# A change to a kernel

A Trainium2 kernel in raw Bass. Each change is traced through the code before it is run; then its result is given, and at the end why.

## The inputs

From the reference program:

~~~python
kernel_name = 'mk_vit_tower_postln_d1_tok_img768_r4_eac02f'
~~~

The reference program's inputs, by name, type and shape:

~~~text
x: float32 [16, 96, 96, 3]
L0_tok_W: float32 [768, 192]
L0_tok_b: float32 [192]
L0_attn_w_qkv: float32 [2304, 192]
L0_attn_w_out: float32 [192, 768]
L0_attn_b_out: float32 [192]
L0_attn_scale: float32 [12]
L0_ffn_Wr: float32 [192, 8]
L0_ffn_br: float32 [8]
L0_ffn_Wgu: float32 [8, 192, 384]
L0_ffn_bgu: float32 [8, 384]
L0_ffn_Wd: float32 [8, 192, 192]
L0_ffn_bd: float32 [8, 192]
~~~

## The kernel

This version passes the check below. Parts that the changes do not touch are left out, as marked.

~~~python
import math
import concourse.bass as bass
from concourse import mybir
from contextlib import ExitStack
D = 192
DA, DB = 128, 64
PD, NC = 768, 6
B, SEQ = 16, 36
T = B * SEQ
TH = T // 2
H, DH = 12, 64
NP = H // 2
E, FI = 8, 192
NPAIR = E // 2
NT = 3 * NPAIR
IMG = 3
GRP = IMG * SEQ
SIZES = [GRP] * (B // IMG) + [SEQ * (B % IMG)] * (B % IMG > 0)
OFFS = [GRP * g for g in range(len(SIZES))]
NG = len(SIZES)
NU = 2 * NG
BANK = 512
HB = 3
LN_EPS, NORM_EPS = 1e-5, 1e-8
ALPHA, LIMIT = 1.702, 7.0
MASKED = -2.0 ** 126
C_TOKB, C_BOUT, C_SCALE, C_BR, C_BGU, C_IOTA, C_WR, C_BD = 0, 2, 4, 10, 18, 42, 50, 66
C_SMALL = C_BD + D
TD = 96
NACT = 6
XW = T + D
def vit_layer(nc, xw, w_qkv_a, w_qkv_b, w_out, w_gu_a, w_gu_b, w_down, small, out):
    f32, f32r, bf16, u32 = mybir.dt.float32, mybir.dt.float32r, mybir.dt.bfloat16, mybir.dt.uint32
    ALU = mybir.AluOpType
    ACT = mybir.ActivationFunctionType
    X = mybir.AxisListType.X
    ctx = ExitStack()
    with ctx:
        def sb(name, shape, dt=f32):
            return ctx.enter_context(nc.sbuf_tensor(name, shape, dt))
        def sem(name):
            return ctx.enter_context(nc.semaphore(name))
        def f(ap):
            return ap.bitcast(f32)
# ... lines 45 to 58 left out
        V = sb("V", [128, NG, PD])
        Pr = sb("Pr", [128, 2, 6 * GRP])
        PT = sb("PT", [128, 2, 6 * GRP])
        oT = sb("oT", [128, 2, NP, GRP])
        h1 = sb("h1", [128, 2, 256])
        h1T = sb("h1T", [128, 2, T])
        w2T = sb("w2T", [40, T], f32r)
        glu = sb("glu", [128, 4, TH])
        upw = sb("upw", [128, 4, TH])
        acts = sb("acts", [128, NACT, TH])
        zT = sb("zT", [128, 2, TH])
        res = sb("res", [128, 6, D])
        ident = sb("ident", [128, 128])
        fold = sb("fold", [128, 128])
        minus_r = sb("minus_r", [128, 128], f32r)
        onehot_f = sb("onehot_f", [40, E * 128])
        onehot = sb("onehot", [40, E * 128], f32r)
        bd_hi = sb("bd_hi", [40, D], f32r)
        bd_lo = sb("bd_lo", [40, D], f32r)
        filler = sb("filler", [128, BANK], bf16)
        mask_lf = sb("mask_lf", [128, GRP])
        mask_rf = sb("mask_rf", [128, HB * GRP])
        mask_l = sb("mask_l", [128, GRP], bf16)
        mask_r = sb("mask_r", [128, HB * GRP], bf16)
        inv_scale = sb("inv_scale", [128, NP])
        bup1 = sb("bup1", [128, NT])
        half = sb("half", [128, 1])
# ... lines 86 to 90 left out
        mv = sb("mv", [128, 2])
        var_e = sb("var_e", [128, 1])
        rstd = sb("rstd", [128, 1])
# ... lines 94 to 99 left out
        ps = ctx.enter_context(nc.psum_tensor("ps", [128, 8, BANK], f32))
        def halves(bank):
            return ps[:, bank:bank + 2, 0:TH]
        def two(ap):
            return ap.rearrange("p (a n) -> p a n", a=2)
        s_x = [sem(f"s_x{i}") for i in range(NC)]
        s_wq = [sem(f"s_wq{i}") for i in range(6)]
        s_wg = [sem(f"s_wg{i}") for i in range(NPAIR)]
        s_wd = [sem(f"s_wd{i}") for i in range(2)]
        (s_small, s_wo, s_dup, s_out) = [sem(n) for n in ("s_small", "s_wo", "s_dup", "s_out")]
        (s_filler, s_fill, s_sel, s_const, s_smprep, s_bdhi, s_tok, s_hta, s_htd, s_hb,
         s_qk, s_sq, s_raw, s_ss, s_fold, s_rt1, s_eps, s_rec, s_r, s_v, s_vev, s_qn, s_kn0, s_kn,
         s_s, s_mx, s_sub, s_e, s_sum, s_rinv, s_p, s_pt, s_ptev, s_pv, s_oev, s_op,
         s_st, s_mv, s_ve, s_rstd, s_h1, s_ht, s_h1T, s_lgm, s_lg, s_top, s_gap, s_ti, s_idx, s_egap,
         s_rs, s_p1, s_sel0, s_sel1, s_w2, s_wt, s_whi, s_wlo,
         s_gm, s_um, s_bm, s_g, s_glu, s_u, s_b, s_act, s_dn, s_z, s_zt,
         s_zst, s_zmv, s_zve, s_zrstd, s_res) = [
            sem(n) for n in (
                "s_filler s_fill s_sel s_const s_smprep s_bdhi s_tok s_hta s_htd s_hb "
                "s_qk s_sq s_raw s_ss s_fold s_rt1 s_eps s_rec s_r s_v s_vev s_qn s_kn0 s_kn "
                "s_s s_mx s_sub s_e s_sum s_rinv s_p s_pt s_ptev s_pv s_oev s_op "
                "s_st s_mv s_ve s_rstd s_h1 s_ht s_h1T s_lgm s_lg s_top s_gap s_ti s_idx s_egap "
                "s_rs s_p1 s_sel0 s_sel1 s_w2 s_wt s_whi s_wlo "
                "s_gm s_um s_bm s_g s_glu s_u s_b s_act s_dn s_z s_zt "
                "s_zst s_zmv s_zve s_zrstd s_res").split()]
        uses = [("qk", m) for m in range(10)] + [("sum", 0), ("qk", 10), ("qk", 11), ("v", 0), ("v", 1), ("sum", 1)]
        uses += [("v", g) for g in range(2, NG)]
        slot = {use: 2 * (n % 4) for n, use in enumerate(uses)}
        def slot_read(use):
            n = uses.index(use)
            if n < 4:
                return None
            kind, j = uses[n - 4]
            return {"qk": s_raw, "sum": s_rt1, "v": s_vev}[kind], j + 1
        def s_bank(u):
            return 2 * (u % 2)
        O_BANK, W_COL = 6, HB * GRP
        L_BANK, HT_COL, LG_COL = 7, D, D + 2 * GRP
        ACC = 6
        def place(n):
            return n if n < Z0_AT else n + 1
        Z0_AT = NT + 4
        def e_bank(n):
            return 3 * (place(n) % 2)
        def z_bank(a):
            return 3 * ((Z0_AT if a == 0 else 2 * NT + 1) % 2)
        block = ctx.enter_context(nc.Block())
        @block.sync
        def _(sp):
            for c in range(NC):
                sp.dma_start(xs[:, c], xw[c]).then_inc(s_x[c], 16)
                if c == 0:
                    sp.dma_start(sm[:, :], small).then_inc(s_small, 16)
            for s in range(3):
                sp.dma_start(wqa[:, s], w_qkv_a[s]).then_inc(s_wq[2 * s], 16)
                sp.dma_start(wqb[0:64, s], w_qkv_b[s]).then_inc(s_wq[2 * s + 1], 16)
                sp.dma_start(wqb[64:128, s], w_qkv_b[s]).then_inc(s_wq[2 * s + 1], 16)
            sp.wait_ge(s_hta, 2)
            sp.dma_start(hT[64:128, 1, 0:TH], hT[0:64, 1, 0:TH]).then_inc(s_dup, 16)
            sp.wait_ge(s_htd, 2)
            sp.dma_start(hT[0:64, 1, TH:T], hT[64:128, 1, TH:T]).then_inc(s_dup, 16)
            sp.dma_start(wout[:, :, :], w_out).then_inc(s_wo, 16)
            for s in range(NPAIR):
                sp.dma_start(wga[:, s], w_gu_a[s]).then_inc(s_wg[s], 16)
                sp.dma_start(wgb[:, s], w_gu_b[s]).then_inc(s_wg[s], 16)
            for s in range(2):
                sp.dma_start(wd[:, 6 * s:6 * s + 6], w_down[s]).then_inc(s_wd[s], 16)
            for j in range(6):
                sp.wait_ge(s_res, j + 1)
                sp.dma_start(out[TD * j:TD * j + TD, :], res[0:TD, j, :]).then_inc(s_out, 16)
            sp.wait_ge(s_out, 16 * 6)
        @block.gpsimd
        def _(pool):
            nc.gpsimd.memset(filler[:, :], 0.0).then_inc(s_filler, 1)
            for t, value in ((ident[:, :], 0.0), (fold[:, :], 0.0), (onehot_f[:, :], 0.0), (mask_lf[:, :], 0.0),
                             (half[:, :], -0.5), (euler[:, :], math.e), (w2[:, :], 0.0), (mask_rf[:, :], MASKED)):
                nc.gpsimd.memset(t, value).then_inc(s_fill, 1)
            pool.wait_ge(s_fill, 8)
            def fill(ap, base, pattern, value, n):
                pool.wait_ge(s_sel, n)
                nc.gpsimd.affine_select(out=ap, in_=ap, compare_op=ALU.not_equal, fill=value, base=base,
                                        pattern=pattern, channel_multiplier=1).then_inc(s_sel, 1)
            nc.gpsimd.affine_select(out=ident[:, :], in_=ident[:, :], compare_op=ALU.not_equal, fill=1.0, base=0,
                                    pattern=[[-1, 128]], channel_multiplier=1).then_inc(s_sel, 1)
            fold3 = fold[:, :].rearrange("p (a n) -> p a n", a=2)
            fill(fold3, 0, [[0, 2], [-1, 64]], 1.0, 1)
            fill(fold3, -64, [[0, 2], [-1, 64]], 1.0, 2)
            fill(mask_lf[:, :].rearrange("p (a n) -> p a n", a=IMG), 0, [[-1, IMG], [0, SEQ]], 1.0, 3)
            fill(mask_rf[:, :].rearrange("p (h a n) -> p h a n", h=HB, a=IMG), 0, [[0, HB], [-1, IMG], [0, SEQ]], 0.0, 4)
            onehot3 = onehot_f[:, :].rearrange("p (e n) -> p e n", e=E)
            fill(onehot3, 0, [[-1, E], [0, 128]], 1.0, 5)
            fill(onehot3, -32, [[-1, E], [0, 128]], 1.0, 6)
            for m in (1, 2, 3, 4, 5, 7, 8, 9, 10, 11):
                t = m // NP
                pool.wait_ge(s_sq, m + 1)
                if m % NP > 1:
                    pool.wait_ge(s_ss, m - 1 - t)
                nc.gpsimd.tensor_tensor(ss[:, t], ss[:, t], sq[:, m % 3], ALU.add).then_inc(s_ss, 1)
            def k_norm(g):
                n, o = SIZES[g], OFFS[g]
                kk = qk[:, NP:2 * NP, o:o + n]
                if g == 1:
                    pool.wait_ge(s_r, 2)
                    pool.wait_ge(s_raw, 12)
                nc.gpsimd.tensor_tensor(kk, kk, rnorm[:, 1:2, o:o + n].to_broadcast([128, NP, n]),
                                        ALU.mult).then_inc(s_kn, 1)
            def probs(u):
                n = SIZES[u // 2]
                pool.wait_ge(s_rinv, u + 1)
                pp = Pr[0:n, u % 2, 0:6 * n].rearrange("p (h j) -> p h j", h=6)
                nc.gpsimd.tensor_tensor(pp, pp, rinv[0:n, u % 2, :].unsqueeze(2).to_broadcast([n, 6, n]),
                                        ALU.mult).then_inc(s_p, 1)
            def root(g, n, ve, done):
                pool.wait_ge(ve, g + 1)
                nc.gpsimd.tensor_tensor(rstd[0:n, :], var_e[0:n, :], half[0:n, :], ALU.pow).then_inc(done, 1)
            def gap_exp(g):
                n = SIZES[g]
                pool.wait_ge(s_gap, g + 1)
                nc.gpsimd.tensor_tensor(rt[0:n, 3:4], euler[0:n, :], rt[0:n, 2:3], ALU.pow).then_inc(s_egap, 1)
            k_norm(1)
            for k in range(0, 18):
                if k < NU:
                    probs(k)
                if k >= 3 and k % 2 == 1 and k // 2 - 1 < NG:
                    root(k // 2 - 1, SIZES[k // 2 - 1], s_ve, s_rstd)
                if k % 2 == 0 and 2 + k // 2 < NG:
                    k_norm(2 + k // 2)
                if k >= 4 and k % 2 == 0 and k // 2 - 2 < NG:
                    gap_exp(k // 2 - 2)
            for j in range(6):
                root(j, TD, s_zve, s_zrstd)
        @block.scalar
        def _(act):
            act.wait_ge(s_small, 16)
            nc.scalar.activation(bd_hi[:, :], sm[0:40, C_BD:C_SMALL], ACT.Copy).then_inc(s_bdhi, 1)
            act.wait_ge(s_tok, 1)
            nc.scalar.activation(hT[:, 0, 0:TH], ps[:, 4, 0:TH], ACT.Identity,
                                 bias=sm[:, C_TOKB:C_TOKB + 1]).then_inc(s_hta, 1)
            act.wait_ge(s_tok, 3)
            nc.scalar.activation(hT[0:64, 1, 0:TH], ps[0:64, 6, 0:TH], ACT.Identity,
                                 bias=sm[0:64, C_TOKB + 1:C_TOKB + 2]).then_inc(s_hta, 1)
            def square(m):
                act.wait_ge(s_qk, m + 1)
                if m % NP >= 4:
                    act.wait_ge(s_ss, m - 3 - m // NP)
                elif m >= NP and m % NP >= 1:
                    act.wait_ge(s_ss, 5)
                dst = ss[:, m // NP] if m % NP == 0 else sq[:, m % 3]
                nc.scalar.activation(two(dst), halves(slot["qk", m]), ACT.Square).then_inc(s_sq, 1)
            def root1(t):
                act.wait_ge(s_fold, t + 1)
                nc.scalar.activation(two(rnorm[:, t]), halves(slot["sum", t]), ACT.Sqrt).then_inc(s_rt1, 1)
            def root2(t):
                act.wait_ge(s_rec, t + 1)
                nc.scalar.activation(rnorm[:, t], rnorm[:, t], ACT.Sqrt).then_inc(s_r, 1)
            def h_bias(t):
                if t == 0:
                    act.wait_ge(s_hta, 2)
                    act.wait_ge(s_htd, 2)
                    act.wait_ge(s_dup, 32)
                nc.scalar.activation(hb[:, t], hT[:, t], ACT.Identity,
                                     bias=sm[:, C_BOUT + t:C_BOUT + t + 1]).then_inc(s_hb, 1)
            def v_evac(g):
                n = SIZES[g]
                act.wait_ge(s_v, g + 1)
                nc.scalar.activation(V[0:n, g].rearrange("p (a n) -> p a n", a=2),
                                     ps[0:n, slot["v", g]:slot["v", g] + 2, 0:PD // 2], ACT.Copy).then_inc(s_vev, 1)
            for m in range(10):
                square(m)
# ... lines 269 to 278 left out
            for g in range(2, NG):
                v_evac(g)
            def exps(u):
                n = SIZES[u // 2]
                act.wait_ge(s_sub, u + 1)
                if u >= 2:
                    act.wait_ge(s_pt, u - 1)
                b = s_bank(u)
                nc.scalar.activation(Pr[0:n, u % 2, 0:6 * n].rearrange("p (b n) -> p b n", b=2),
                                     ps[0:n, b:b + 2, 0:HB * n], ACT.Exp).then_inc(s_e, 1)
            def pt_evac(u):
                n = SIZES[u // 2]
                act.wait_ge(s_pt, u + 1)
                if u >= 2:
                    act.wait_ge(s_pv, u - 1)
                nc.scalar.activation(PT[0:n, u % 2, 0:6 * n].rearrange("p (b n) -> p b n", b=2),
                                     ps[0:n, 4:6, 0:HB * n], ACT.Copy).then_inc(s_ptev, 1)
            def o_evac(u):
                g, j = divmod(u, 2)
                n = SIZES[g]
                act.wait_ge(s_pv, u + 1)
                if g >= 2:
                    act.wait_ge(s_op, g - 1)
                nc.scalar.activation(oT[:, g % 2, 3 * j:3 * j + 3, 0:n],
                                     ps[:, O_BANK, 0:HB * n].rearrange("p (m n) -> p m n", m=3), ACT.Copy)\
                    .then_inc(s_oev, 1)
            def h1_evac(g):
                n, o = SIZES[g], OFFS[g]
                act.wait_ge(s_ht, g + 1)
                nc.scalar.activation(h1T[:, 0:2, o:o + n],
                                     ps[:, L_BANK, HT_COL:HT_COL + 2 * n].rearrange("p (k n) -> p k n", k=2),
                                     ACT.Copy).then_inc(s_h1T, 1)
            def w_hi(g):
                n, o = SIZES[g], OFFS[g]
                act.wait_ge(s_wt, g + 1)
                nc.scalar.activation(w2T[:, o:o + n], ps[0:40, O_BANK, W_COL:W_COL + n], ACT.Copy).then_inc(s_whi, 1)
            def expert(n):
                act.wait_ge(s_g, n + 1)
                nc.scalar.activation(glu[:, n % 4], glu[:, n % 4], ACT.Gelu_apprx_sigmoid).then_inc(s_glu, 1)
            for k in range(0, 20):
                if 2 <= k < NU + 2:
                    o_evac(k - 2)
                if k >= 4 and k % 2 == 0 and k // 2 - 2 < NG:
                    h1_evac(k // 2 - 2)
                if k < NU:
                    exps(k)
                if 1 <= k < NU + 1:
                    pt_evac(k - 1)
                if k >= 5 and k % 2 == 1 and k // 2 - 2 < NG:
                    w_hi(k // 2 - 2)
            for n in range(2 * NT):
                expert(n)
        @block.vector
        def _(dve):
            dve.wait_ge(s_small, 16)
            nc.vector.reciprocal(inv_scale[:, :], sm[:, C_SCALE:C_SCALE + NP]).then_inc(s_smprep, 1)
            nc.vector.tensor_scalar_add(bup1[:, :], sm[:, C_BGU:C_BGU + 2 * NT].rearrange(
                "p (s u k) -> p s u k", s=NPAIR, u=2)[:, :, 1], 1.0).then_inc(s_smprep, 1)
            dve.wait_ge(s_bdhi, 1)
            nc.vector.tensor_tensor(bd_lo[:, :], sm[0:40, C_BD:C_SMALL], f(bd_hi[:, :]),
                                    ALU.subtract).then_inc(s_smprep, 1)
            dve.wait_ge(s_sel, 7)
            nc.vector.tensor_scalar(minus_r[:, :], ident[:, :], -1.0, None, ALU.mult)
            nc.vector.tensor_copy(onehot[:, :], onehot_f[:, :])
            nc.vector.tensor_copy(mask_l[:, :], mask_lf[:, :])
# ... lines 344 to 351 left out
            def raw(m):
                dve.wait_ge(s_sq, m + 1)
                if m < NP:
                    nc.vector.tensor_scalar(two(qk[:, m]), halves(slot["qk", m]), inv_scale[:, m:m + 1], None,
                                            ALU.mult).then_inc(s_raw, 1)
                else:
                    nc.vector.tensor_copy(two(qk[:, m]), halves(slot["qk", m])).then_inc(s_raw, 1)
            def reciprocal(t):
                dve.wait_ge(s_rt1, t + 1)
                nc.vector.tensor_scalar_add(rnorm[:, t], rnorm[:, t], NORM_EPS).then_inc(s_eps, 1)
                dve.wait_ge(s_eps, t + 1)
                nc.vector.reciprocal(rnorm[:, t], rnorm[:, t]).then_inc(s_rec, 1)
            def q_norm(g):
                n, o = SIZES[g], OFFS[g]
                qq = qk[:, 0:NP, o:o + n]
                if g == 0:
                    dve.wait_ge(s_r, 1)
                    dve.wait_ge(s_raw, NP)
                nc.vector.tensor_tensor(qq, qq, rnorm[:, 0:1, o:o + n].to_broadcast([128, NP, n]),
                                        ALU.mult).then_inc(s_qn, 1)
            def first_k():
                kk = qk[:, NP:2 * NP, 0:GRP]
                dve.wait_ge(s_r, 2)
                dve.wait_ge(s_raw, 12)
                nc.vector.tensor_tensor(kk, kk, rnorm[:, 1:2, 0:GRP].to_broadcast([128, NP, GRP]),
                                        ALU.mult).then_inc(s_kn0, 1)
            dve.wait_ge(s_smprep, 3)
            for m in range(11):
# ... lines 380 to 385 left out
            first_k()
            def row_max(u):
                n = SIZES[u // 2]
                dve.wait_ge(s_s, u + 1)
                if u >= 2:
                    dve.wait_ge(s_sub, u - 1)
                b = s_bank(u)
                nc.vector.reduce_max(mx_r[0:n, u % 2, :].rearrange("p (b h) -> p b h", b=2),
                                     ps[0:n, b:b + 2, 0:HB * n].rearrange("p b (h j) -> p b h j", h=HB),
                                     X).then_inc(s_mx, 1)
            def sum_recip(u):
                n = SIZES[u // 2]
                dve.wait_ge(s_e, u + 1)
                nc.vector.reduce_sum(psum_e[0:n, u % 2, :], Pr[0:n, u % 2, 0:6 * n].rearrange("p (h j) -> p h j", h=6),
                                     X).then_inc(s_sum, 1)
                dve.wait_ge(s_sum, u + 1)
                if u >= 2:
                    dve.wait_ge(s_p, u - 1)
                nc.vector.reciprocal(rinv[0:n, u % 2, :], psum_e[0:n, u % 2, :]).then_inc(s_rinv, 1)
            def statistics(g, src, st_done, mv_done, ve_done):
                n = src.shape[0]
                nc.vector.bn_stats(stats[0:n, :], src).then_inc(st_done, 1)
                dve.wait_ge(st_done, g + 1)
                nc.vector.bn_aggr(mv[0:n, :], stats[0:n, :]).then_inc(mv_done, 1)
                dve.wait_ge(mv_done, g + 1)
                nc.vector.tensor_scalar_add(var_e[0:n, :], mv[0:n, 1:2], LN_EPS).then_inc(ve_done, 1)
            def ln1_stats(g):
                n = SIZES[g]
                dve.wait_ge(s_op, g + 1)
                if g >= 1:
                    dve.wait_ge(s_h1, g)
                statistics(g, ps[0:n, L_BANK, 0:D], s_st, s_mv, s_ve)
            def ln1(g):
                n = SIZES[g]
                dve.wait_ge(s_rstd, g + 1)
                if g >= 2:
                    dve.wait_ge(s_ht, g - 1)
                nc.vector.tensor_scalar(h1[0:n, g % 2, 0:D], ps[0:n, L_BANK, 0:D], mv[0:n, 0:1], rstd[0:n, 0:1],
                                        ALU.subtract, ALU.mult).then_inc(s_h1, 1)
            def router_top(g):
                n = SIZES[g]
                dve.wait_ge(s_lgm, g + 1)
                nc.vector.tensor_tensor(lg[0:n, :], ps[0:n, L_BANK, LG_COL:LG_COL + 8], sm[0:n, C_BR:C_BR + 8],
                                        ALU.add).then_inc(s_lg, 1)
                dve.wait_ge(s_lg, g + 1)
                nc.vector.max(top[0:n, :], lg[0:n, :]).then_inc(s_top, 1)
                dve.wait_ge(s_top, g + 1)
                nc.vector.tensor_tensor(rt[0:n, 2:3], top[0:n, 1:2], top[0:n, 0:1], ALU.subtract).then_inc(s_gap, 1)
                nc.vector.max_index(top_i[0:n, :], top[0:n, :], lg[0:n, :]).then_inc(s_ti, 1)
                dve.wait_ge(s_ti, g + 1)
                nc.vector.tensor_copy(rt[0:n, 0:2], top_i[0:n, 0:2]).then_inc(s_idx, 1)
            def router_weights(g):
                n = SIZES[g]
                iota = sm[0:n, C_IOTA:C_IOTA + 8]
                dve.wait_ge(s_egap, g + 1)
                nc.vector.tensor_scalar_add(rt[0:n, 6:7], rt[0:n, 3:4], 1.0).then_inc(s_rs, 1)
                dve.wait_ge(s_idx, g + 1)
                nc.vector.tensor_scalar(sel[0:n, 0], iota, rt[0:n, 1:2], rt[0:n, 3:4], ALU.is_equal,
                                        ALU.mult).then_inc(s_sel0, 1)
                dve.wait_ge(s_rs, g + 1)
                nc.vector.reciprocal(rt[0:n, 4:5], rt[0:n, 6:7]).then_inc(s_p1, 1)
                dve.wait_ge(s_sel0, g + 1)
                nc.vector.scalar_tensor_tensor(out=sel[0:n, 1], in0=iota, scalar=rt[0:n, 0:1], in1=sel[0:n, 0],
                                               op0=ALU.is_equal, op1=ALU.add).then_inc(s_sel1, 1)
                dve.wait_ge(s_sel1, g + 1)
                dve.wait_ge(s_p1, g + 1)
                if g >= 1:
                    dve.wait_ge(s_wt, g)
                nc.vector.tensor_scalar(w2[0:n, :].rearrange("p (a e) -> p a e", a=2)[:, :, 0:8],
                                        sel[0:n, 1:2, :].to_broadcast([n, 2, 8]), rt[0:n, 4:5], None,
                                        ALU.mult).then_inc(s_w2, 1)
            def w_lo(g):
                n, o = SIZES[g], OFFS[g]
                dve.wait_ge(s_whi, g + 1)
                nc.vector.tensor_tensor(w2T[32:40, o:o + n], ps[32:40, O_BANK, W_COL:W_COL + n],
                                        f(w2T[32:40, o:o + n]), ALU.subtract).then_inc(s_wlo, 1)
            def expert_in(n):
                c = n % NT
                s, k = divmod(c, 3)
                cg = C_BGU + 6 * s + k
                b = e_bank(n)
                dve.wait_ge(s_gm, n + 1)
                if n >= 4:
                    dve.wait_ge(s_act, n - 3)
                nc.vector.tensor_scalar(glu[:, n % 4], ps[:, b, 0:TH], sm[:, cg:cg + 1], LIMIT,
                                        ALU.add, ALU.min).then_inc(s_g, 1)
                dve.wait_ge(s_um, n + 1)
                nc.vector.tensor_scalar(upw[:, n % 4], ps[:, b + 1, 0:TH], bup1[:, c:c + 1], LIMIT + 1,
                                        ALU.add, ALU.min).then_inc(s_u, 1)
                if n >= 1:
                    expert_act(n - 1)
                dve.wait_ge(s_bm, n + 1)
                dve.wait_ge(s_u, n + 1)
                nc.vector.scalar_tensor_tensor(out=upw[:, n % 4], in0=upw[:, n % 4], scalar=1.0 - LIMIT,
                                               in1=ps[:, b + 2, 0:TH], op0=ALU.max, op1=ALU.mult).then_inc(s_b, 1)
            def expert_act(n):
                dve.wait_ge(s_glu, n + 1)
                dve.wait_ge(s_b, n + 1)
                if n >= NACT:
                    dve.wait_ge(s_dn, n - NACT + 1)
                nc.vector.tensor_tensor(acts[:, n % NACT], upw[:, n % 4], glu[:, n % 4], ALU.mult).then_inc(s_act, 1)
            def z_sum(a):
                cols = slice(TH * a, TH * a + TH)
                dve.wait_ge(s_dn, NT * (a + 1))
                if a == 1:
                    dve.wait_ge(s_zt, 1)
                nc.vector.tensor_tensor(zT[:, 0], ps[:, ACC, 0:TH], h1T[:, 0, cols], ALU.add).then_inc(s_z, 1)
                nc.vector.scalar_tensor_tensor(out=zT[:, 1], in0=h1T[:, 1, cols], scalar=0.5, in1=ps[:, ACC + 1, 0:TH],
                                               op0=ALU.mult, op1=ALU.add).then_inc(s_z, 1)
            def ln2(j):
                a, i = divmod(j, 3)
                tile = ps[0:TD, z_bank(a) + i // 2, D * (i % 2):D * (i % 2) + D]
                dve.wait_ge(s_zt, a + 1)
                if j >= 1:
                    dve.wait_ge(s_res, j)
                statistics(j, tile, s_zst, s_zmv, s_zve)
                dve.wait_ge(s_zrstd, j + 1)
                nc.vector.tensor_scalar(res[0:TD, j, :], tile, mv[0:TD, 0:1], rstd[0:TD, 0:1],
                                        ALU.subtract, ALU.mult).then_inc(s_res, 1)
            for k in range(0, 20):
                if k < NU:
                    row_max(k)
                if k >= 3 and k % 2 == 1 and k // 2 - 1 < NG:
                    ln1_stats(k // 2 - 1)
                if k >= 4 and k % 2 == 0 and k // 2 - 2 < NG:
                    router_top(k // 2 - 2)
                if k < NU:
                    sum_recip(k)
                if k >= 3 and k % 2 == 1 and k // 2 - 1 < NG:
                    ln1(k // 2 - 1)
                if k >= 5 and k % 2 == 1 and k // 2 - 2 < NG:
                    w_lo(k // 2 - 2)
                if k >= 4 and k % 2 == 0 and k // 2 - 2 < NG:
                    router_weights(k // 2 - 2)
                if k % 2 == 0 and 2 + k // 2 < NG:
                    q_norm(2 + k // 2)
            for n in range(2 * NT):
                expert_in(n)
                if n == NT + 2:
                    z_sum(0)
                if n == NT + 4:
                    for j in range(3):
                        ln2(j)
            expert_act(2 * NT - 1)
            z_sum(1)
            for j in range(3, 6):
                ln2(j)
        @block.tensor
        def _(pe):
            mm = nc.tensor.matmul
            def keep_warm(n):
                for _ in range(n):
                    mm(ps[:, 3, :], filler[:, 0:128], filler[:, :], start=True, stop=True)
            pe.wait_ge(s_filler, 1)
            keep_warm(14)
            for c in range(NC):
                pe.wait_ge(s_x[c], 16)
                first, last = c == 0, c == NC - 1
                for a in range(2):
# ... lines 545 to 552 left out
            def qk_unit(m):
# ... lines 554 to 560 left out
                for a in range(2):
                    if m == 0:
                        pe.wait_ge(s_htd if a else s_hta, 1)
                    mm(ps[:, b + a, 0:TH], wqa[:, s, cols], hT[:, 0, TH * a:TH * a + TH], start=True, stop=False)
                if p == 0:
                    pe.wait_ge(s_wq[2 * s + 1], 32)
                for a in range(2):
                    if m == 0:
                        pe.wait_ge(s_htd if a else s_hta, 2)
                    r = slice(64 * a, 64 * a + 64)
                    last = mm(ps[:, b + a, 0:TH], wqb[r, s, cols], hT[r, 1, TH * a:TH * a + TH], start=False, stop=True)
# ... lines 572 to 606 left out
            for g in range(2, NG):
                v_proj(g)
            def scores(u):
                g, j = divmod(u, 2)
                n, o = SIZES[g], OFFS[g]
                b = s_bank(u)
                if u == 0:
                    pe.wait_ge(s_const, 1)
                if u < 2:
                    pe.wait_ge(s_vev, u + 3)
                else:
                    pe.wait_ge(s_e, u - 1)
                for i in range(2):
                    mm(ps[0:n, b + i, 0:HB * n], mask_l[:, 0:n],
                       mask_r[:, :].rearrange("p (h j) -> p h j", h=HB)[:, :, 0:n], start=True, stop=False,
                       skip_group_check=True)
                pe.wait_ge(s_qn, g + 1)
                if g == 0:
                    pe.wait_ge(s_kn0, 1)
                else:
                    pe.wait_ge(s_kn, g)
                for m in range(3):
                    for i in range(2):
                        r = slice(64 * i, 64 * i + 64)
                        last = mm(ps[0:n, b + i, m * n:(m + 1) * n], qk[r, 3 * j + m, o:o + n],
                                  qk[r, NP + 3 * j + m, o:o + n], start=False, stop=False, skip_group_check=True)
                last.then_inc(s_s, 1)
            def subtract_max(u):
                n = SIZES[u // 2]
                b = s_bank(u)
                pe.wait_ge(s_mx, u + 1)
                for i in range(2):
                    last = mm(ps[0:n, b + i, 0:HB * n], minus_r[0:n, 0:n],
                              mx_r[0:n, u % 2, HB * i:HB * i + HB].unsqueeze(2).to_broadcast([n, HB, n]),
                              start=False, stop=True, skip_group_check=True)
                last.then_inc(s_sub, 1)
            def p_transpose(u):
                n = SIZES[u // 2]
                if u == 0:
                    pe.wait_ge(s_vev, NG - 1)
                else:
                    pe.wait_ge(s_ptev, u)
                pe.wait_ge(s_p, u + 1)
                for i in range(2):
                    for m in range(3):
                        last = nc.tensor.transpose(ps[0:n, 4 + i, m * n:(m + 1) * n],
                                                   Pr[0:n, u % 2, (3 * i + m) * n:(3 * i + m + 1) * n], ident[0:n, 0:n])
                last.then_inc(s_pt, 1)
            def weighted(u):
                g, j = divmod(u, 2)
                n = SIZES[g]
                pe.wait_ge(s_ptev, u + 1)
                if u == 0:
                    pe.wait_ge(s_vev, NG)
                else:
                    pe.wait_ge(s_oev, u)
                if u >= 4 and u % 2 == 0:
                    pe.wait_ge(s_wlo, u // 2 - 1)
                for m in range(3):
                    for i in range(2):
                        c = 128 * (3 * j + m) + 64 * i
                        last = mm(ps[64 * i:64 * i + 64, O_BANK, m * n:(m + 1) * n], V[0:n, g, c:c + 64],
                                  PT[0:n, u % 2, (3 * i + m) * n:(3 * i + m + 1) * n], start=True, stop=True)
                last.then_inc(s_pv, 1)
            def project(g):
                n, o = SIZES[g], OFFS[g]
                pe.wait_ge(s_oev, 2 * g + 2)
                if g == 0:
                    pe.wait_ge(s_wo, 16)
                    pe.wait_ge(s_hb, 2)
                else:
                    pe.wait_ge(s_h1, g)
                    pe.wait_ge(s_h1T, g)
                    pe.wait_ge(s_lg, g)
                tok = slice(o, o + n)
                for m in range(NP):
                    mm(ps[0:n, L_BANK, 0:D], oT[:, g % 2, m, 0:n], wout[:, m, :], start=(m == 0), stop=False,
                       skip_group_check=True)
                mm(ps[0:n, L_BANK, 0:DA], hb[:, 0, tok], ident[:, :], start=False, stop=False, skip_group_check=True)
                mm(ps[0:n, L_BANK, DA:D], hb[0:64, 1, tok], ident[0:64, 0:DB], start=False, stop=True,
                   skip_group_check=True).then_inc(s_op, 1)
            def h1_transpose(g):
                n = SIZES[g]
                pe.wait_ge(s_h1, g + 1)
                nc.tensor.transpose(ps[:, L_BANK, HT_COL:HT_COL + n], h1[0:n, g % 2, 0:DA], ident[0:n, 0:n])
                for i in range(2):
                    last = mm(ps[64 * i:64 * i + 64, L_BANK, HT_COL + n:HT_COL + 2 * n], h1[0:n, g % 2, DA:D],
                              ident[0:n, 0:n], start=True, stop=True, skip_group_check=True)
                last.then_inc(s_ht, 1)
            def logits(g):
                n, o = SIZES[g], OFFS[g]
                tok = slice(o, o + n)
                pe.wait_ge(s_h1T, g + 1)
                out_ap = ps[0:n, L_BANK, LG_COL:LG_COL + 8]
                mm(out_ap, h1T[:, 0, tok], sm[:, C_WR:C_WR + 8], start=True, stop=False, skip_group_check=True)
                mm(out_ap, h1T[0:64, 1, tok], sm[0:64, C_WR + 8:C_WR + 16], start=False, stop=True,
                   skip_group_check=True).then_inc(s_lgm, 1)
            def w_transpose(g):
                n = SIZES[g]
                pe.wait_ge(s_w2, g + 1)
                pe.wait_ge(s_oev, min(2 * g + 4, NU))
                nc.tensor.transpose(ps[0:40, O_BANK, W_COL:W_COL + n], w2[0:n, 0:40], ident[0:n, 0:n]).then_inc(s_wt, 1)
            def expert(n):
                a, c = divmod(n, NT)
                s, k = divmod(c, 3)
                cols = slice(TH * a, TH * a + TH)
                b = e_bank(n)
                if n == 0:
                    pe.wait_ge(s_e, NU)
                    pe.wait_ge(s_h1T, 3)
                    pe.wait_ge(s_wlo, 3)
                if n == 1:
                    pe.wait_ge(s_ptev, NU)
                if n == NT:
                    pe.wait_ge(s_h1T, NG)
                if a == 0 and k == 0:
                    pe.wait_ge(s_wg[s], 32)
                back = [q for q in range(2 * NT) if place(q) == place(n) - 2]
                z_back = place(n) - 2 == Z0_AT
                if z_back:
                    pe.wait_ge(s_res, 3)
                for u in range(2):
                    if back:
                        pe.wait_ge((s_g, s_u)[u], back[0] + 1)
                    mm(ps[:, b + u, 0:TH], wga[:, s, 384 * u + 128 * k:384 * u + 128 * k + 128], h1T[:, 0, cols],
                       start=True, stop=False)
                for u in range(2):
                    r = slice(64 * u, 64 * u + 64)
                    last = mm(ps[:, b + u, 0:TH], wgb[r, s, 128 * k:128 * k + 128], h1T[r, 1, cols],
                              start=False, stop=True)
                    last.then_inc((s_gm, s_um)[u], 1)
                if back:
                    pe.wait_ge(s_b, back[0] + 1)
                if n == NT:
                    pe.wait_ge(s_wlo, NG)
                first = 256 * s + (0, 128, 64)[k]
                mm(ps[:, b + 2, 0:TH], onehot[:, first:first + 128], w2T[:, cols], start=True, stop=True)\
                    .then_inc(s_bm, 1)
            def down_bias(a):
                if a == 0:
                    pe.wait_ge(s_oev, NU)
                    pe.wait_ge(s_wlo, NG)
                    pe.wait_ge(s_lg, NG)
                else:
                    pe.wait_ge(s_z, 2)
                cols = slice(TH * a, TH * a + TH)
                for part, begin in ((bd_hi, True), (bd_lo, False)):
                    mm(ps[:, ACC, 0:TH], part[:, 0:DA], w2T[:, cols], start=begin, stop=False, skip_group_check=True)
                    mm(ps[0:64, ACC + 1, 0:TH], part[:, DA:D], w2T[:, cols], start=begin, stop=False,
                       skip_group_check=True)
            def down(n):
                a, c = divmod(n, NT)
                if a == 0 and c % 6 == 0:
                    pe.wait_ge(s_wd[c // 6], 16)
                pe.wait_ge(s_act, n + 2)
                for i in range(2):
                    mm(ps[:, ACC, 0:TH], wd[:, c + i, 0:DA], acts[:, (n + i) % NACT], start=False,
                       stop=(c + i == NT - 1), skip_group_check=True)
                for i in range(2):
                    last = mm(ps[64 * i:64 * i + 64, ACC + 1, 0:TH], wd[:, c + i, DA:D], acts[:, (n + i) % NACT],
                              start=(i == 1 and c == 0), stop=(c == NT - 2), skip_group_check=True)
                    last.then_inc(s_dn, 1)
            def z_tiles(a):
                b = z_bank(a)
                pe.wait_ge(s_z, 2 * a + 2)
                if a == 0:
                    pe.wait_ge(s_g, Z0_AT - 1)
                    pe.wait_ge(s_u, Z0_AT - 1)
                else:
                    pe.wait_ge(s_g, 2 * NT)
                    pe.wait_ge(s_u, 2 * NT)
                for i in range(3):
                    o = D * (i % 2)
                    tok = slice(TD * i, TD * i + TD)
                    nc.tensor.transpose(ps[0:TD, b + i // 2, o:o + DA], zT[:, 0, tok], ident[:, :])
                    last = mm(ps[0:TD, b + i // 2, o + DA:o + D], zT[:, 1, tok], fold[:, 0:DB], start=True, stop=True)
                last.then_inc(s_zt, 1)
            for k in range(0, 20):
                if k < NU:
                    scores(k)
                if 2 <= k < NU + 2:
                    weighted(k - 2)
                if k >= 4 and k % 2 == 0 and k // 2 - 2 < NG:
                    h1_transpose(k // 2 - 2)
                if k < NU:
                    subtract_max(k)
                if 1 <= k < NU + 1:
                    p_transpose(k - 1)
                if k >= 4 and k % 2 == 0 and k // 2 - 2 < NG:
                    logits(k // 2 - 2)
                if k >= 5 and k % 2 == 1 and k // 2 - 2 < NG:
                    w_transpose(k // 2 - 2)
                if k >= 3 and k % 2 == 1 and k // 2 - 1 < NG:
                    project(k // 2 - 1)
            down_bias(0)
            for n in range(2 * NT):
                expert(n)
                if n == NT + 3:
                    down_bias(1)
                    z_tiles(0)
                if n >= 3 and n % 2 == 1:
                    down(n - 3)
            down(2 * NT - 2)
            z_tiles(1)
def kernel(x, L0_tok_W, L0_tok_b, L0_attn_w_qkv, L0_attn_w_out, L0_attn_b_out, L0_attn_scale, L0_ffn_Wr, L0_ffn_br,
           L0_ffn_Wgu, L0_ffn_bgu, L0_ffn_Wd, L0_ffn_bd):
    import numpy as np
    import concourse.bacc as bacc
    from concourse.bass_utils import run_bass_kernel_spmd
    def arr(a):
        return np.asarray(a)
    p = 16
    xT = arr(x).reshape(B, 6, p, 6, p, 3).transpose(2, 4, 5, 0, 1, 3).reshape(NC, 128, T)
    w_tok = arr(L0_tok_W).reshape(NC, 128, D)
# ... lines 821 to 823 left out
    def tiles(a):
        lead = a.shape[0]
        a = a.reshape(lead, NPAIR, 2, 2, FI)
        full = a[..., :DA].transpose(0, 1, 3, 2, 4).reshape(lead, NPAIR, 2, 2 * DA)
        rest = a[..., DA:].transpose(0, 1, 3, 2, 4).reshape(lead, NPAIR, 2, 2 * DB)
        return np.concatenate([full, rest], axis=3).reshape(lead, NPAIR, 6 * 128)
# ... lines 830 to 850 left out
    for name, a in ins.items():
        arrays[name] = np.ascontiguousarray(a)
        aps.append(nc.dram_tensor(name, a.shape, mybir.dt.float32, kind="ExternalInput").ap())
    out = nc.dram_tensor("out", (T, D), mybir.dt.float32, kind="ExternalOutput").ap()
# ... lines 855 to 858 left out
~~~

## The check

Each version is built for the chip and then run in the instruction-level simulator with its race detector on. The run must end, and the outputs must be finite and agree with the reference within bounds. A version can fail by a data race, a semaphore race, a deadlock, NaN or inf, wrong values, a read of memory that it has not written, or a refusal by the build. The simulator fills memory that was never written with NaN and refuses most reads of bytes that still belong to an earlier tile.

## Change 1, to the kernel above

~~~diff
--- before.py
+++ after.py
@@ -27,7 +27,7 @@
 C_TOKB, C_BOUT, C_SCALE, C_BR, C_BGU, C_IOTA, C_WR, C_BD = 0, 2, 4, 10, 18, 42, 50, 66
 C_SMALL = C_BD + D
 TD = 96
-NACT = 6
+NACT = 8
 XW = T + D
 def vit_layer(nc, xw, w_qkv_a, w_qkv_b, w_out, w_gu_a, w_gu_b, w_down, small, out):
     f32, f32r, bf16, u32 = mybir.dt.float32, mybir.dt.float32r, mybir.dt.bfloat16, mybir.dt.uint32
@@ -68,6 +68,11 @@
         acts = sb("acts", [128, NACT, TH])
         zT = sb("zT", [128, 2, TH])
         res = sb("res", [128, 6, D])
+        zs = sb("zs", [128, 3, D])
+        zstats = sb("zstats", [128, 3, 6])
+        zmv = sb("zmv", [128, 2, 3, 2])
+        zvar = sb("zvar", [128, 2, 3])
+        zrstd = sb("zrstd", [128, 2, 3])
         ident = sb("ident", [128, 128])
         fold = sb("fold", [128, 128])
         minus_r = sb("minus_r", [128, 128], f32r)
@@ -112,7 +117,7 @@
          s_s, s_mx, s_sub, s_e, s_sum, s_rinv, s_p, s_pt, s_ptev, s_pv, s_oev, s_op,
          s_st, s_mv, s_ve, s_rstd, s_h1, s_ht, s_h1T, s_lgm, s_lg, s_top, s_gap, s_ti, s_idx, s_egap,
          s_rs, s_p1, s_sel0, s_sel1, s_w2, s_wt, s_whi, s_wlo,
-         s_gm, s_um, s_bm, s_g, s_glu, s_u, s_b, s_act, s_dn, s_z, s_zt,
+         s_gm, s_um, s_bm, s_g, s_glu, s_u, s_b, s_act, s_dn, s_z, s_zt, s_zs,
          s_zst, s_zmv, s_zve, s_zrstd, s_res) = [
             sem(n) for n in (
                 "s_filler s_fill s_sel s_const s_smprep s_bdhi s_tok s_hta s_htd s_hb "
@@ -120,7 +125,7 @@
                 "s_s s_mx s_sub s_e s_sum s_rinv s_p s_pt s_ptev s_pv s_oev s_op "
                 "s_st s_mv s_ve s_rstd s_h1 s_ht s_h1T s_lgm s_lg s_top s_gap s_ti s_idx s_egap "
                 "s_rs s_p1 s_sel0 s_sel1 s_w2 s_wt s_whi s_wlo "
-                "s_gm s_um s_bm s_g s_glu s_u s_b s_act s_dn s_z s_zt "
+                "s_gm s_um s_bm s_g s_glu s_u s_b s_act s_dn s_z s_zt s_zs "
                 "s_zst s_zmv s_zve s_zrstd s_res").split()]
         uses = [("qk", m) for m in range(10)] + [("sum", 0), ("qk", 10), ("qk", 11), ("v", 0), ("v", 1), ("sum", 1)]
         uses += [("v", g) for g in range(2, NG)]
@@ -218,16 +223,18 @@
                 nc.gpsimd.tensor_tensor(rt[0:n, 3:4], euler[0:n, :], rt[0:n, 2:3], ALU.pow).then_inc(s_egap, 1)
             k_norm(1)
             for k in range(0, 18):
+                if k >= 4 and k % 2 == 0 and k // 2 - 2 < NG:
+                    root(k // 2 - 2, SIZES[k // 2 - 2], s_ve, s_rstd)
+                if k >= 5 and k % 2 == 1 and k // 2 - 2 < NG:
+                    gap_exp(k // 2 - 2)
                 if k < NU:
                     probs(k)
-                if k >= 3 and k % 2 == 1 and k // 2 - 1 < NG:
-                    root(k // 2 - 1, SIZES[k // 2 - 1], s_ve, s_rstd)
                 if k % 2 == 0 and 2 + k // 2 < NG:
                     k_norm(2 + k // 2)
-                if k >= 4 and k % 2 == 0 and k // 2 - 2 < NG:
-                    gap_exp(k // 2 - 2)
-            for j in range(6):
-                root(j, TD, s_zve, s_zrstd)
+            for a in range(2):
+                pool.wait_ge(s_zve, a + 1)
+                nc.gpsimd.tensor_tensor(zrstd[0:TD, a, :], zvar[0:TD, a, :], half[0:TD, :].to_broadcast([TD, 3]),
+                                        ALU.pow).then_inc(s_zrstd, 1)
         @block.scalar
         def _(act):
             act.wait_ge(s_small, 16)
@@ -315,19 +322,28 @@
             def expert(n):
                 act.wait_ge(s_g, n + 1)
                 nc.scalar.activation(glu[:, n % 4], glu[:, n % 4], ACT.Gelu_apprx_sigmoid).then_inc(s_glu, 1)
-            for k in range(0, 20):
+            def z_evac():
+                act.wait_ge(s_zt, 1)
+                nc.scalar.activation(zs[0:TD, 0:2, :], ps[0:TD, z_bank(0), 0:2 * D].rearrange("p (i n) -> p i n", i=2),
+                                     ACT.Copy).then_inc(s_zs, 1)
+                nc.scalar.activation(zs[0:TD, 2, :], ps[0:TD, z_bank(0) + 1, 0:D], ACT.Copy).then_inc(s_zs, 1)
+            for k in range(0, 18):
+                if k < NU:
+                    exps(k)
                 if 2 <= k < NU + 2:
                     o_evac(k - 2)
+                for n in {13: (0,), 14: (1, 2), 15: (3, 4), 16: (5, 6)}.get(k, ()):
+                    expert(n)
+                if 1 <= k < NU + 1:
+                    pt_evac(k - 1)
                 if k >= 4 and k % 2 == 0 and k // 2 - 2 < NG:
                     h1_evac(k // 2 - 2)
-                if k < NU:
-                    exps(k)
-                if 1 <= k < NU + 1:
-                    pt_evac(k - 1)
-                if k >= 5 and k % 2 == 1 and k // 2 - 2 < NG:
-                    w_hi(k // 2 - 2)
-            for n in range(2 * NT):
+                if k >= 6 and k % 2 == 0 and k // 2 - 3 < NG:
+                    w_hi(k // 2 - 3)
+            for n in range(7, 2 * NT):
                 expert(n)
+                if n == NT + 3:
+                    z_evac()
         @block.vector
         def _(dve):
             dve.wait_ge(s_small, 16)
@@ -492,44 +508,61 @@
                 nc.vector.tensor_tensor(zT[:, 0], ps[:, ACC, 0:TH], h1T[:, 0, cols], ALU.add).then_inc(s_z, 1)
                 nc.vector.scalar_tensor_tensor(out=zT[:, 1], in0=h1T[:, 1, cols], scalar=0.5, in1=ps[:, ACC + 1, 0:TH],
                                                op0=ALU.mult, op1=ALU.add).then_inc(s_z, 1)
-            def ln2(j):
-                a, i = divmod(j, 3)
-                tile = ps[0:TD, z_bank(a) + i // 2, D * (i % 2):D * (i % 2) + D]
-                dve.wait_ge(s_zt, a + 1)
-                if j >= 1:
-                    dve.wait_ge(s_res, j)
-                statistics(j, tile, s_zst, s_zmv, s_zve)
-                dve.wait_ge(s_zrstd, j + 1)
-                nc.vector.tensor_scalar(res[0:TD, j, :], tile, mv[0:TD, 0:1], rstd[0:TD, 0:1],
-                                        ALU.subtract, ALU.mult).then_inc(s_res, 1)
-            for k in range(0, 20):
-                if k < NU:
-                    row_max(k)
-                if k >= 3 and k % 2 == 1 and k // 2 - 1 < NG:
-                    ln1_stats(k // 2 - 1)
+            def z_tile(a, i):
+                if a == 0:
+                    return zs[0:TD, i, :]
+                return ps[0:TD, z_bank(1) + i // 2, D * (i % 2):D * (i % 2) + D]
+            def ln2_stats(a):
+                if a == 0:
+                    dve.wait_ge(s_zs, 2)
+                else:
+                    dve.wait_ge(s_zt, 2)
+                for i in range(3):
+                    nc.vector.bn_stats(zstats[0:TD, i, :], z_tile(a, i)).then_inc(s_zst, 1)
+                for i in range(3):
+                    dve.wait_ge(s_zst, 3 * a + i + 1)
+                    nc.vector.bn_aggr(zmv[0:TD, a, i, :], zstats[0:TD, i, :]).then_inc(s_zmv, 1)
+                dve.wait_ge(s_zmv, 3 * a + 3)
+                nc.vector.tensor_scalar_add(zvar[0:TD, a, :], zmv[0:TD, a, :, 1], LN_EPS).then_inc(s_zve, 1)
+            def ln2_scale(a):
+                dve.wait_ge(s_zrstd, a + 1)
+                for i in range(3):
+                    nc.vector.tensor_scalar(res[0:TD, 3 * a + i, :], z_tile(a, i), zmv[0:TD, a, i, 0:1],
+                                            zrstd[0:TD, a, i:i + 1], ALU.subtract, ALU.mult).then_inc(s_res, 1)
+            row_max(0)
+            for k in range(0, 18):
                 if k >= 4 and k % 2 == 0 and k // 2 - 2 < NG:
+                    ln1_stats(k // 2 - 2)
+                if k >= 7 and k % 2 == 1 and k // 2 - 3 < NG:
+                    w_lo(k // 2 - 3)
+                if k >= 5 and k % 2 == 1 and k // 2 - 2 < NG:
                     router_top(k // 2 - 2)
+                if k + 1 < NU:
+                    row_max(k + 1)
+                for n in {12: (0,), 13: (1,), 14: (3,), 15: (5,), 16: (7,)}.get(k, ()):
+                    expert_in(n)
+                if k >= 4 and k % 2 == 0 and k // 2 - 2 < NG:
+                    ln1(k // 2 - 2)
                 if k < NU:
                     sum_recip(k)
-                if k >= 3 and k % 2 == 1 and k // 2 - 1 < NG:
-                    ln1(k // 2 - 1)
+                for n in {13: (2,), 14: (4,), 15: (6,)}.get(k, ()):
+                    expert_in(n)
                 if k >= 5 and k % 2 == 1 and k // 2 - 2 < NG:
-                    w_lo(k // 2 - 2)
-                if k >= 4 and k % 2 == 0 and k // 2 - 2 < NG:
                     router_weights(k // 2 - 2)
                 if k % 2 == 0 and 2 + k // 2 < NG:
                     q_norm(2 + k // 2)
-            for n in range(2 * NT):
+            for n in range(8, 2 * NT):
                 expert_in(n)
                 if n == NT + 2:
                     z_sum(0)
-                if n == NT + 4:
-                    for j in range(3):
-                        ln2(j)
+                if n == NT + 5:
+                    ln2_stats(0)
+                if n == NT + 6:
+                    ln2_scale(0)
             expert_act(2 * NT - 1)
             z_sum(1)
-            for j in range(3, 6):
-                ln2(j)
+            ln2_stats(1)
+            ln2_scale(1)
         @block.tensor
         def _(pe):
             mm = nc.tensor.matmul
@@ -660,8 +693,8 @@
                     pe.wait_ge(s_vev, NG)
                 else:
                     pe.wait_ge(s_oev, u)
-                if u >= 4 and u % 2 == 0:
-                    pe.wait_ge(s_wlo, u // 2 - 1)
+                if u >= 5 and u % 2 == 1:
+                    pe.wait_ge(s_wlo, (u - 3) // 2)
                 for m in range(3):
                     for i in range(2):
                         c = 128 * (3 * j + m) + 64 * i
@@ -704,7 +737,7 @@
             def w_transpose(g):
                 n = SIZES[g]
                 pe.wait_ge(s_w2, g + 1)
-                pe.wait_ge(s_oev, min(2 * g + 4, NU))
+                pe.wait_ge(s_oev, min(2 * g + 5, NU))
                 nc.tensor.transpose(ps[0:40, O_BANK, W_COL:W_COL + n], w2[0:n, 0:40], ident[0:n, 0:n]).then_inc(s_wt, 1)
             def expert(n):
                 a, c = divmod(n, NT)
@@ -724,7 +757,7 @@
                 back = [q for q in range(2 * NT) if place(q) == place(n) - 2]
                 z_back = place(n) - 2 == Z0_AT
                 if z_back:
-                    pe.wait_ge(s_res, 3)
+                    pe.wait_ge(s_zs, 2)
                 for u in range(2):
                     if back:
                         pe.wait_ge((s_g, s_u)[u], back[0] + 1)
@@ -781,31 +814,41 @@
                     nc.tensor.transpose(ps[0:TD, b + i // 2, o:o + DA], zT[:, 0, tok], ident[:, :])
                     last = mm(ps[0:TD, b + i // 2, o + DA:o + D], zT[:, 1, tok], fold[:, 0:DB], start=True, stop=True)
                 last.then_inc(s_zt, 1)
-            for k in range(0, 20):
+            scores(0)
+            for k in range(0, 17):
                 if k < NU:
-                    scores(k)
+                    subtract_max(k)
+                if k + 1 < NU:
+                    scores(k + 1)
                 if 2 <= k < NU + 2:
                     weighted(k - 2)
-                if k >= 4 and k % 2 == 0 and k // 2 - 2 < NG:
-                    h1_transpose(k // 2 - 2)
-                if k < NU:
-                    subtract_max(k)
+                for n in {12: (0, 1), 13: (2,), 14: (4,), 15: (6,)}.get(k, ()):
+                    expert(n)
                 if 1 <= k < NU + 1:
                     p_transpose(k - 1)
                 if k >= 4 and k % 2 == 0 and k // 2 - 2 < NG:
-                    logits(k // 2 - 2)
-                if k >= 5 and k % 2 == 1 and k // 2 - 2 < NG:
-                    w_transpose(k // 2 - 2)
+                    h1_transpose(k // 2 - 2)
+                if k >= 6 and k % 2 == 0 and k // 2 - 3 < NG:
+                    w_transpose(k // 2 - 3)
+                for n in {13: (3,), 14: (5,), 15: (7,)}.get(k, ()):
+                    expert(n)
                 if k >= 3 and k % 2 == 1 and k // 2 - 1 < NG:
                     project(k // 2 - 1)
+                if k >= 4 and k % 2 == 0 and k // 2 - 2 < NG:
+                    logits(k // 2 - 2)
             down_bias(0)
-            for n in range(2 * NT):
+            down(0)
+            for n in range(8, 2 * NT):
                 expert(n)
                 if n == NT + 3:
                     down_bias(1)
                     z_tiles(0)
-                if n >= 3 and n % 2 == 1:
-                    down(n - 3)
+                if n == 8:
+                    down(2)
+                if n >= 9 and n % 2 == 1:
+                    down(n - 5 if n < 12 else n - 3)
+                if n == 12:
+                    down(8)
             down(2 * NT - 2)
             z_tiles(1)
 def kernel(x, L0_tok_W, L0_tok_b, L0_attn_w_qkv, L0_attn_w_out, L0_attn_b_out, L0_attn_scale, L0_ffn_Wr, L0_ffn_br,
~~~

### Trace

1. Hunks in order.
- `NACT` goes 6 to 8: `acts` grows by 2·288·4 = 2304 B per partition.
- New SBUF `zs` (2304 B), `zstats`, `zmv`, `zvar`, `zrstd`; new semaphore `s_zs` in both lists.
- GpSimd: `root` and `gap_exp` move in the loop. The six final roots become two pows on `zvar` and `zrstd`.
- ScalarE: `z_evac` copies banks 3 and 4 to `zs`. The loop is reordered over `range(0, 18)`, experts 0..6 are placed at k = 13..16, and `w_hi` is one step later.
- VectorE: `ln2` splits into `ln2_stats` and `ln2_scale`; `row_max` runs one ahead; experts 0..7 are woven in at k = 12..16.
- TensorE: the `s_wlo` wait moves to odd u in `weighted`; `w_transpose` waits `min(2 * g + 5, NU)`; `z_back` waits `s_zs`. The loop is reordered with `scores` one ahead, experts 0..7 at k = 12..15, and the downs rescheduled.

2. Constants. `B // IMG` = 5 and `B % IMG` = 1, so SIZES = five of 108 and one of 36. NG = 6, NU = 12, T = 576, TH = 288, NT = 12, Z0_AT = 16. The score banks are 0,1 for even u and 2,3 for odd u. `p_transpose` writes banks 4,5. O_BANK is 6 and L_BANK is 7. Expert 0 uses banks 0..2 and expert 1 uses banks 3..5.

3. Does the score run-ahead stall at the start? TensorE issues scores(0), subtract_max(0), scores(1). scores(0) waits `s_vev` 3 and scores(1) waits `s_vev` 4, both increments of ScalarE's `v_evac` before its loop. subtract_max(0) needs `s_mx` 1, and `row_max(0)` stands before the VectorE loop. scores(2) waits `s_e` 1, which exps(0) gives after subtract_max(0). No cycle.

4. Middle trip, k = 4. TensorE: subtract_max(4), scores(5), weighted(2), p_transpose(3), h1_transpose(0), logits(0). VectorE: ln1_stats(0) waits `s_op` 1, from project(0) at TensorE k = 3; then row_max(5), ln1(0), sum_recip(4). ln1(0) waits `s_rstd` 1, from GpSimd's root(0) at the head of its k = 4, ahead of probs(4). h1_transpose(0) follows ln1(0); h1_evac(0) is last on ScalarE at k = 4; logits(0) then runs. The trip turns over.

5. Is bank 7 overwritten early? project(1) at k = 5 waits `s_h1` 1, `s_h1T` 1 and `s_lg` 1. router_top(0) opens VectorE k = 5 and supplies `s_lg` 1 before row_max(6). All three readers of the bank are covered by those waits.

6. Does O_BANK still hold for the moved w transposes? w_transpose(0) at k = 6 waits `s_oev` 5; o_evac(4) on ScalarE at k = 6 gives it, since weighted(4) is issued earlier at k = 6. w_hi(0) ends ScalarE k = 6 and w_lo(0) opens VectorE k = 7. weighted(5) at k = 7 waits `s_wlo` (5-3)//2 = 1. The next writer of the bank is behind the last reader. gap_exp(0) at GpSimd k = 5 waits `s_gap` 1 from router_top(0), also in order, and router_weights(0) at VectorE k = 5 supplies `s_w2` 1.

7. First woven expert, k = 12. TensorE: no subtract_max (12 is not below NU), no scores, weighted(10), then `{12: (0, 1), ...}` gives expert(0). It waits `s_e` 12 (exps(11) at ScalarE k = 11), `s_h1T` 3 (h1_evac(2) at k = 8) and `s_wlo` 3 (w_lo(2) at VectorE k = 11). Is exps(11) reachable? It needs `s_sub` 12 from subtract_max(11) at TensorE k = 11, and `s_pt` 10 from p_transpose(9) at k = 10. Both are earlier. The weight waits `s_wg` depend only on DMAs and on the sync queue's waits for `s_hta` and `s_htd` ahead of them, which are met before the loops. Expert 0 can issue.

8. Next on the same queue, still k = 12, is expert(1). The unchanged lines read `if n == 1:` / `pe.wait_ge(s_ptev, NU)`, that is `s_ptev >= 12`. Who gives the twelfth increment? The only increment of `s_ptev` is in `pt_evac`, one per u, so pt_evac(11) is required. That call opens with `act.wait_ge(s_pt, u + 1)`, so `s_pt >= 12`.

9. Who gives `s_pt` its twelfth? Only `p_transpose`, one per u, so p_transpose(11). In the new TensorE loop the expert tuple is written before `if 1 <= k < NU + 1: p_transpose(k - 1)`, and for k = 12 that call is p_transpose(11). It therefore stands behind expert(1) on the same queue. In the old code expert(1) came after the whole loop, so p_transpose(11) preceded it.

10. Could the wait be passed over? The wait is an instruction in TensorE's own stream; the Trainium skill describes each engine as having its own instruction stream and program counter, and its TensorE reordering covers only pulling LDWEIGHTS ahead of matmuls, not running past a semaphore wait. With p_transpose(11) never issued, `s_pt` stays at 11 and `s_ptev` at 11 at most. The cycle is expert(1) → pt_evac(11) → p_transpose(11) → expert(1), on every schedule. The diff contains no hunk over those `n == 1` lines; its neighbouring hunks end at `a, c = divmod(n, NT)` and resume at `back = ...`.

11. Does anything fail before that? The race possibilities up to k = 12: `mv` and `var_e` are rewritten by ln1_stats(g), which waits `s_h1` g. `h1[g % 2]` is guarded by `s_ht` g-1. `rt` column 2 is rewritten only after router_weights(g-1) waited `s_egap`. `Pr` is rewritten by exps(u) after `s_pt` u-1, and scores(u) waits `s_e` u-1 before reusing its banks. expert(0) enters banks 0..2 only after `s_e` 12, so both score users are done, and bank 2 carries no later attention work. None of these opens.

12. Build checks. `zs` destinations are fp32 SBUF written by ScalarE from PSUM. `zvar` and `zrstd` are SBUF, so GpSimd's pow is legal in memory terms. The z copy reads 384 columns of bank 3, inside 512. One semaphore more stays below the 256 on the core, of which some are reserved. SBUF growth is about 5 KB, but the total cannot be formed because declarations are left out.

13. The z path for completeness. ln2_stats(0) waits `s_zs` 2, and expert(16), with place 17 and banks 3..5, is not the z_back trip. place 18 is expert(17), which waits `s_zs` 2 after `z_evac` at ScalarE n = 15. This would be sound, but it is never reached. Parts of kernel, norm_sum, qk_unit and v_proj are left out and do not touch the cycle.

14. Weighing. The one certain fault is the circular wait at TensorE k = 12. Earlier trips show neither a race nor a missing write, and no build rule is clearly broken. The forecast is that the run stops with TensorE held at `s_ptev >= 12`.

Verdict before the run: it deadlocks (chance of passing: 2 in 100).

### Result

The version deadlocked.

~~~text
DeadlockException: Deadlock detected!
simulate(): machine quiescent with 36 timeline(s) still parked — deadlock:
  core 0 I-1732: parked on SemWait { wait: SyncWait { sync_type: semaphore, id: 154, ant_name: Some("s_ptev"), wait_mode: sem_ge_imm, wait_value: Some(12), wait_reg: None }, receive_overhead_ns: 29 }
  core 0 I-211: parked on SemWait { wait: SyncWait { sync_type: semaphore, id: 168, ant_name: Some("s_gap"), wait_mode: sem_ge_imm, wait_value: Some(5), wait_reg: None }, receive_overhead_ns: 35 }
[cut]
~~~

## Trying a fix

Steps 8 to 10 found this fault. The parked I-1732 waits `s_ptev` 12 in TensorE's `expert(1)`, ahead of `p_transpose(11)`. The other shown wait, `s_gap` 5, is GpSimd's `gap_exp(4)`, starved downstream; the message is cut after it. The tuple `12: (0, 1)` needs splitting.

~~~diff
--- before.py
+++ after.py
@@ -823,5 +823,5 @@
                 if 2 <= k < NU + 2:
                     weighted(k - 2)
-                for n in {12: (0, 1), 13: (2,), 14: (4,), 15: (6,)}.get(k, ()):
+                for n in {12: (0,), 13: (2,), 14: (4,), 15: (6,)}.get(k, ()):
                     expert(n)
                 if 1 <= k < NU + 1:
@@ -831,5 +831,5 @@
                 if k >= 6 and k % 2 == 0 and k // 2 - 3 < NG:
                     w_transpose(k // 2 - 3)
-                for n in {13: (3,), 14: (5,), 15: (7,)}.get(k, ()):
+                for n in {12: (1,), 13: (3,), 14: (5,), 15: (7,)}.get(k, ()):
                     expert(n)
                 if k >= 3 and k % 2 == 1 and k // 2 - 1 < NG:
~~~

`p_transpose(11)` now precedes `expert(1)`, so `pt_evac(11)` can raise `s_ptev` to 12 before banks 4 and 5 are reused. `h1_transpose(4)` and `w_transpose(3)` need only `expert(0)` and earlier work. Experts stay in order, and the later waits up to `z_tiles(1)` resolve when followed across the queues. What remains is a hidden race among the reordered bank users, which looks less likely than a pass. Chance of passing: 87 in 100.

The patched version passed the check.

The run confirms the cure: with the wait kept, the split tuples let the program end with right values in the simulator; the patched version was not run on a chip. It gives up `expert(1)` ahead of the last transpose, and puts it behind `h1_transpose(4)` and `w_transpose(3)` too, more than this fault asked. The rest of the weave stays. The two tuple edits are one move: the first alone would drop `expert(1)`, and the second alone would issue it twice.

## Why change 1 failed

The rule comes from the code: a wait must not precede, on its own queue, the instruction that its increment depends on, even through another engine. In the original kernel all experts followed the whole attention loop, which kept `expert(1)` clear of it. `expert(0)` has no such wait and may go first. A chip would hang too, since the Trainium skill's page on debugging hangs lists unsatisfiable semaphore waits as a cause; not run there.

The trace in hindsight. The forecast was right, and by the real cause. Steps 8 to 10 decided it, and they hold.

False steps:
- Step 1, "copies banks 3 and 4 to `zs`": `z_bank(0)` is 3 * (16 % 2) = 0, so banks 0 and 1.
- Step 12, "384 columns of bank 3": bank 0. The bound of 512 still holds.
- Step 5, "All three readers": in the attention loop four calls read bank 7, namely `ln1_stats`, `ln1`, `h1_evac` and `router_top`. The waits cover all four.

The z path of step 13 was not reached in the failing version; the patched version ran it and passed. The SBUF total that step 12 left open fits as well, since the patch changes no declaration. No deciding step rested on left-out lines.

To carry over. When work from a later phase is woven into an earlier loop, check each wait it carries, in particular one for a full count such as `NU`, against what still stands behind it on the same engine's queue. Follow the last increment through the other engines back to that queue.
